# A change to a kernel

A Trainium2 kernel in raw Bass. Each change is traced through the code before it is run; then its result is given, and at the end why.

## The inputs

The reference program's inputs, by name, type and shape:

~~~text
L0_attn_x: float32 [8, 512, 128]
L0_attn_params: float32 [16, 36]
L0_attn_Wv: float32 [128, 128]
L0_attn_bv: float32 [128]
L0_attn_Wo: float32 [128, 128]
L0_attn_bo: float32 [128]
L0_ffn_ln1_w: float32 [2, 128]
L0_ffn_ln1_b: float32 [2, 128]
L0_ffn_ln2_w: float32 [2, 128]
L0_ffn_ln2_b: float32 [2, 128]
L0_ffn_wq: float32 [2, 128, 128]
L0_ffn_wk: float32 [2, 128, 128]
L0_ffn_wv: float32 [2, 128, 128]
L0_ffn_wo: float32 [2, 128, 128]
L0_ffn_bq: float32 [2, 128]
L0_ffn_bk: float32 [2, 128]
L0_ffn_bv: float32 [2, 128]
L0_ffn_bo: float32 [2, 128]
L0_ffn_gate_w: float32 [2, 128, 8]
L0_ffn_gate_b: float32 [2, 8]
L0_ffn_e_w1: float32 [2, 8, 128, 512]
L0_ffn_e_b1: float32 [2, 8, 512]
L0_ffn_e_w2: float32 [2, 8, 512, 128]
L0_ffn_e_b2: float32 [2, 8, 128]
L0_c: float32 [8, 128]
L0_wmod: float32 [128, 768]
~~~

## The kernel

This version passes the check below. Parts that the changes do not touch are left out, as marked.

~~~python
from contextlib import ExitStack
import concourse.bass as bass
from concourse import mybir
F32 = mybir.dt.float32
BF16 = mybir.dt.bfloat16
U32 = mybir.dt.uint32
I32 = mybir.dt.int32
ALU = mybir.AluOpType
ACT = mybir.ActivationFunctionType
AX_X = mybir.AxisListType.X
P = 128
EPS = 1e-5
NEG = -1e30
E_CONST = 2.718281828459045
class Phase:
    def __init__(self, s, first_batch, causal, own_k, stream, wq, wk, wv, bq, bk, bv, hw, hb, n):
        self.s, self.first_batch, self.causal, self.own_k, self.stream = s, first_batch, causal, own_k, stream
        self.wq, self.wk, self.wv, self.bq, self.bk, self.bv = wq, wk, wv, bq, bk, bv
# ... lines 19 to 23 left out
def adaln_block(nc, x_in, params, Wv, bv, Wo, bo, ln1_w, ln1_b, ln2_w, ln2_b, wq, wk, wv, wo, bq, bk, bv2, bo2,
                gate_w, gate_b, e_w1, e_b1, e_w2, e_b2, c_in, wmod, out):
    NB, S, D = x_in.shape
    H = params.shape[0]
    HD = D // H
    TC = S // P
    E = gate_w.shape[2]
    FF = e_w1.shape[3]
    FC = FF // P
    L = gate_w.shape[0]
    HG = 4
    G = H // HG
    PAIRS = H // 2
    STEPS = G * TC
    UNITS = STEPS * HG
    LAG = 8
    SCALE = float(HD) ** -0.5
    assert D == P and HD == 8 and NB == 8 and STEPS == 16 and E == 8 and L == 2
    Q_PARTS = (0, 0, 0, 1, 1, 2)
    K_PARTS = (0, 1, 2, 0, 1, 0)
# ... lines 44 to 50 stand in the diff
            return ctx.enter_context(nc.sbuf_tensor(name, shape, dt))
        def psum(name, shape=(P, 512), dt=F32):
            return ctx.enter_context(nc.psum_tensor(name, list(shape), dt))
        def sem(name):
            return ctx.enter_context(nc.semaphore(name))
        xr = sb("xr", [P, NB * S])
        yr = sb("yr", [P, NB * S])
        ident = sb("ident", [P, P])
        identb = sb("identb", [P, P], BF16)
        mask_q = sb("mask_q", [P, S])
        head_sel = sb("head_sel", [P, 36])
        ones8 = sb("ones8", [E, P])
        blockdiag = sb("blockdiag", [P, H])
        iota8 = sb("iota8", [P, E])
        minus_half = sb("minus_half", [P, NB * TC])
        e_const = sb("e_const", [P, TC])
# ... lines 67 to 72 stand in the diff
        gate_sb = sb("gate_sb", [P, L, E])
        wq_sb = sb("wq_sb", [P, L, P])
        wk_sb = sb("wk_sb", [P, L, P])
        wv_sb = sb("wv_sb", [P, L, P])
        wo_sb = sb("wo_sb", [P, L, P])
        w_outer = sb("w_outer", [P, 2, P])
        wo_gated = sb("wo_gated", [P, P])
        tril_rows = sb("tril_rows", [P, HD])
        tril_block = sb("tril_block", [P, P])
        w1_sb = sb("w1_sb", [P, E, FF])
# ... lines 83 to 87 left out
        condT = sb("condT", [P, NB])
        mod_cols = sb("mod_cols", [P, 2, NB])
# ... lines 90 to 95 left out
        hT = sb("hT", [P, S])
        q_f = sb("q_f", [P, S])
        k_f = sb("k_f", [P, S])
        q_parts = sb("q_parts", [P, 3, S], BF16)
        k_parts = sb("k_parts", [P, 3, S], BF16)
        stacks = sb("stacks", [P, 6, PAIRS, S], BF16)
        Qs = [[stacks[:, 2 * n + a] for a in range(2)] for n in range(2)]
        Ks = [stacks[:, 4 + n] for n in range(2)]
        Vt = [sb(f"Vt{n}", [P, TC, H, 32]) for n in range(2)]
        CAUSAL_AT = [HG * sum(S - P * j for j in range(c)) for c in range(TC + 1)]
        work_all = sb("work", [P, CAUSAL_AT[TC]])
        work = work_all[:, 0:2 * HG * S].rearrange("p (n s) -> p n s", s=S)
        def probs(ph, step):
            c = step % TC
            if ph.causal:
                return work_all[:, CAUSAL_AT[c]:CAUSAL_AT[c + 1]].rearrange("p (h s) -> p h s", h=HG)
            return work[:, step % 2 * HG:(step % 2 + 1) * HG, :]
        flat = work_all
        wmod_sb = flat[:, 0:6 * P]
        w_raw = flat[:, 6 * P:8 * P].rearrange("p (n d) -> p n d", n=2)
        batch_row = flat[0:NB, 8 * P:16 * P].rearrange("p (b d) -> p b d", b=NB)
# ... lines 117 to 122 stand in the diff
        av_sb = [sb(f"av_sb{n}", [P, S]) for n in range(2)]
        recip = sb("recip", [P, TC, HG])
        y_sb = sb("y_sb", [P, TC, P])
        yT = sb("yT", [P, S])
        bias_gated = sb("bias_gated", [P, P])
        stats2 = sb("stats2", [P, TC, 6])
        mean_var2 = sb("mean_var2", [P, TC, 2])
        var_eps2 = sb("var_eps2", [P, TC])
        rstd2 = sb("rstd2", [P, TC])
        hid = [work[:, n * FC:(n + 1) * FC, :] for n in range(2)]
# ... lines 133 to 145 left out
        mv_all = sb("mv_all", [P, NB * TC, 2])
        ve_all = sb("ve_all", [P, NB * TC])
        rstd_all = sb("rstd_all", [P, NB * TC])
        hsum = sb("hsum", [P, NB])
        seq_both = sb("seq_both", [NB, 2, NB, 2])
        seqB = sb("seqB", [P, 2 * NB])
        seq_idx = sb("seq_idx", [P, 2 * NB], I32)
        NSLOT = 4
        w1_slot = [w1_sb[:, n, :] for n in range(NSLOT)]
        w2_slot = [w2_sb[:, n, :, :] for n in range(NSLOT)]
# ... lines 156 to 163 stand in the diff
        HB = banks[0:4]
# ... lines 165 to 172 stand in the diff
        s_x = sem("x_loaded")
        s_w = sem("expert_weights_loaded")
        s_pool0 = sem("pool_setup_chain")
        s_const = sem("constants_built")
        s_dve0 = sem("dve_setup_chain")
        s_pe0 = sem("pe_setup")
        s_act0 = sem("act_setup")
        s_own_pool = sem("pool_own")
        s_own_dve = sem("dve_own")
        s_own_sp = sem("sp_own")
        def attention_names(tag, more=()):
            names = ("stats_done", "rstd_chain", "xn_ready", "xT_ready", "hT_ready", "q_proj", "k_proj", "v_proj",
                     "qf_ready", "q_copied", "kf_ready", "k_copied", "q_split_chain", "k_split_chain", "q_split",
                     "k_split", "q_stacked", "k_stacked", "q_spilled", "k_spilled", "v_ready", "scores_q", "max_done", "max_T", "shift_half",
                     "shift_split", "shift_copied", "shift_rows0", "shift_rows1", "scores_k", "exp_done", "masked", "av_done", "av_copied", "heads_sel",
                     "recip_done", "y_ready", "yT_done", "yT_copied", "out_proj", "bias_added", "residual_done",
                     "mv_chain") + more
            return {n: sem(f"{tag}_{n}") for n in names}
        outer = Phase(attention_names("o", ("wo_gated", "bias_gated", "stats2_done", "tail_chain", "tail_normed",
                                                       "tail_scaled", "tail_done", "mv2_chain")), first_batch=0, causal=False, own_k=False, stream=xr,
                      wq=tril_block[:, :], wk=None, wv=w_outer[:, 0, :], bq=None, bk=None, bv=cols[:, BV:BV + 1],
                      hw=None, hb=None, n=None)
# ... lines 195 to 201 stand in the diff
            "gap_ready", "gap_exp", "gate_chain", "combine_ready", "combine_T", "combineT_copied", "b2_ready",
            "b2_added", "hidden", "gelu_done", "expert_out", "accumulated")}
        seq = {n: sem(f"s_{n}") for n in (
            "mv_chain", "aggregated", "rstd_chain", "rstd_ready", "xn_ready", "xT_ready", "hT_ready", "logits_ready", "gate_chain",
            "gap_ready", "gap_exp", "both_ready", "both_B", "picked", "loaded0", "loaded1", "loaded2", "loaded3", "hidden", "gelu_done", "expert_out",
            "b2_added", "accumulated", "gated", "added", "stored")}
        seq_loaded = [seq["loaded0"], seq["loaded1"], seq["loaded2"], seq["loaded3"]]
        SLOT_DMAS = 4
        def rows_shifted(ph, g):
            return (ph.s["shift_rows0"], ph.s["shift_rows1"])[g % 2]
        def tokens(stream, b, c=None):
            if c is None:
                return stream[:, bass.ds(b * S, S)].rearrange("p (c d) -> p c d", c=TC)
            return stream[:, bass.ds(b * S + c * P, P)]
        def batches(eng, ph, body):
            n = ph.first_batch
            body(n, 0, False, True, True)
            with eng.Fori(0, (NB - 2) // 2) as j:
                body(j * 2 + (n + 1), 1, True, True, True)
                body(j * 2 + (n + 2), 0, True, True, True)
            body(n + NB - 1, 1, True, True, False)
            body(n + NB, 0, True, False, False)
        def second_pass(i, q, prev, cur, k, lag):
            if k < lag:
# ... lines 226 to 232 stand in the diff
            return banks[first_banks(ph) + u % (5 - first_banks(ph))]
        def weigh_lag(ph):
            return LAG + 2 if ph.causal else LAG + 1
        def select_step(ph):
            return weigh_lag(ph) - LAG
        def first_width(ph, c):
            return (c + 1) * P if ph.causal else S
        def second_low(ph, c):
            return c * P if ph.causal else 0
        block = ctx.enter_context(nc.Block())
        @block.sync
        def _(sp):
            def load(dst, src, **kw):
                sp.dma_start(dst, src, **kw).then_inc(s_ld, 16)
            def load_x(b, s):
                sp.dma_start(xr[:, b * S:(b + 1) * S].rearrange("p (c d) -> p c d", c=TC),
                             x_in[b].rearrange("(c p) d -> p c d", p=P)).then_inc(s, 16)
            load_x(0, s_x0)
            load(cond[:, :], c_in)
            load(wmod_sb[:, :], wmod)
            load(w_raw[:, 0, :], Wv)
            load(w_raw[:, 1, :], Wo)
            sp.wait_ge(s_const, 1)
            for r in range(HD):
                load(tril_rows[r::HD, 0:r + 1],
                     params[:, r * (r + 1) // 2:r * (r + 1) // 2 + r + 1], allow_slow_non_contiguous=(r == 0))
            for n, v in enumerate((ln1_w, ln1_b, ln2_w, ln2_b, bq, bk)):
                load(rows[2 * n:2 * n + 2, :], v)
            load(rows[B1:BV, :], e_b1.rearrange("l e (f p) -> (l e f) p", p=P))
            load(rows[BV:BV + 1, :], bv.unsqueeze(0))
            load(rows[BV + 1:NROW, :], bv2)
            load(bias_row[:, 0, :], bo.partition_broadcast(P))
            for n in range(L):
# ... lines 266 to 273 stand in the diff
            for b in range(1, NB):
# ... lines 275 to 302 stand in the diff
                for n in range(HG):
                    sp.dma_start(Qs[q][n % 2][SHIFT_ROW:SHIFT_ROW + 2, 2 * g + n // 2, :], shift[g % 2][n::HG, :]).then_inc(rows_shifted(ph, g), 16)
            def attention(ph):
                n = ph.first_batch
                spill_q(ph, n)
                spill_k(ph, n)
                stack_q(ph, n, 0)
                stack_k(ph, n, 0)
                def body(i, q, prev, cur, nxt):
# ... lines 312 to 327 left out
                batches(sp, ph, body)
# ... lines 329 to 331 left out
            sp.wait_ge(seq["picked"], 1)
            def fill_slots(j):
                for slot in range(NSLOT):
                    n = j * NSLOT + slot
                    sp.sem_inc(s_own_sp, 1)
                    e = sp.value_load(seq_idx[0:1, bass.ds(n, 1)], min_val=0, max_val=E - 1)
                    wait(sp, seq["accumulated"], n - NSLOT + 1)
                    sp.wait_ge(seq["picked"], 1)
                    for dst, src in (
                        (w1_slot[slot], e_w1[1, bass.ds(e, 1), :, :].rearrange("o d f -> (o d) f")),
                        (w2_slot[slot], e_w2[1, bass.ds(e, 1), :, :].rearrange("o (f p) d -> p (o f) d", p=P)),
                        (b1_slot[slot][:, :], cols[:, bass.ds(e * FC + (B1 + E * FC), FC)]),
                        (b2_slot[slot], e_b2[1, bass.ds(e, 1), :].rearrange("o d -> (o d)").partition_broadcast(P)),
                    ):
                        sp.dma_start(dst, src).then_inc(seq_loaded[slot], 16)
            fill_slots(0)
            with sp.Fori(1, NB // 2) as j:
                fill_slots(j)
        @block.gpsimd
        def _(pool):
            chain = [0]
            def link(ins):
                chain[0] += 1
                ins.then_inc(s_pool0, 1)
                pool.wait_ge(s_pool0, chain[0])
            link(pool.memset(tril_rows[:, :], 0.0))
            pool.memset(ones8[:, :], 1.0).then_inc(s_const, 1)
            for t in (ident, identb, mask_q, head_sel, batch_row):
                link(pool.memset(t[:], 0.0))
            link(pool.memset(blockdiag[:, :], 1.0))
            def select(t, pattern, op, fill, base, mult):
                link(pool.affine_select(out=t, in_=t, compare_op=op, fill=fill, base=base, pattern=pattern,
                                        channel_multiplier=mult))
            select(ident[:, :], [[-1, P]], ALU.not_equal, 1.0, 0, 1)
            select(blockdiag[:, :], [[-HD, H]], ALU.is_ge, 0.0, 0, 1)
            select(blockdiag[:, :], [[HD, H]], ALU.is_ge, 0.0, HD - 1, -1)
            select(batch_row[:, :, :], [[-1, NB], [0, P]], ALU.not_equal, 1.0, 0, 1)
            select(identb[:, :], [[-1, P]], ALU.not_equal, 1.0, 0, 1)
            select(mask_q[:, S - P:S], [[-1, P]], ALU.is_ge, NEG, 0, 1)
            select(head_sel[:, 0:32].rearrange("p (j d) -> p j d", j=HG), [[-32, HG], [-1, HD]], ALU.not_equal, 1.0, 0, 1)
            select(head_sel[:, 32:36], [[-32, HG]], ALU.not_equal, 1.0, -HD, 1)
            link(pool.memset(minus_half[:, :], -0.5))
            link(pool.memset(e_const[:, :], E_CONST))
            link(pool.memset(wo_gated[:, :], 0.0))
# ... lines 376 to 379 left out
            pool.wait_ge(s_dve0, DVE_SETUP)
            def wait(eng, sem_, value):
# ... lines 382 to 386 left out
                eng.sem_inc(s_own_pool, 1)
            def normalise(piece, dst, src, mv, s_stats, s_chain, done, ve, rs, n):
                if piece == 0:
                    wait(pool, s_stats, n + 1)
                    pool.tensor_scalar(ve[:, :], mv[:, :, 1], EPS, None, ALU.add).then_inc(s_chain, 1)
                    wait(pool, s_chain, n * 3 + 1)
                    pool.tensor_tensor(rs[:, :], ve[:, :], minus_half[:, 0:TC], ALU.pow).then_inc(s_chain, 1)
                elif piece == 1:
                    pool.tensor_tensor(dst, src, mv[:, :, 0:1].to_broadcast([P, TC, P]), ALU.subtract).then_inc(s_chain, 1)
                else:
                    wait(pool, s_chain, n * 3 + 3)
                    pool.tensor_tensor(dst, dst, rs[:, :].unsqueeze(2).to_broadcast([P, TC, P]), ALU.mult).then_inc(done, 1)
            def split(piece, full, parts, s_full, s_high, s_chain, done, b):
                if piece == 0:
                    wait(pool, s_full, b + 1)
                    wait(pool, s_high, b + 1)
                    pool.tensor_tensor(full[:, :], full[:, :], parts[:, 0, :], ALU.subtract).then_inc(s_chain, 1)
                elif piece == 1:
                    wait(pool, s_chain, b * 2 + 1)
                    pool.tensor_scalar(parts[:, 1, :], full[:, :], 1.0, None, ALU.mult).then_inc(s_chain, 1)
                else:
                    wait(pool, s_chain, b * 2 + 2)
                    pool.tensor_tensor(parts[:, 2, :], full[:, :], parts[:, 1, :], ALU.subtract).then_inc(done, 1)
            def attention(ph):
# ... lines 411 to 416 left out
                def bias(b, q):
# ... lines 418 to 428 left out
                    pool.tensor_tensor(t, t, row.unsqueeze(1).to_broadcast([P, TC, P]), ALU.add).then_inc(s["bias_added"], 1)
# ... lines 430 to 433 left out
                def tail(b):
# ... lines 435 to 439 left out
                    pool.tensor_tensor(t, t, modB[:, bass.ds(b, 1), 2, :].to_broadcast([P, TC, P]), ALU.mult)\
                        .then_inc(s["tail_scaled"], 1)
                    wait(pool, s["tail_scaled"], b + 1)
                    pool.tensor_tensor(t, t, modB[:, bass.ds(b, 1), 1, :].to_broadcast([P, TC, P]), ALU.add)\
                        .then_inc(s["tail_done"], 1)
                def split_q(b, piece):
                    split(piece, q_f, q_parts, s["qf_ready"], s["q_copied"], s["q_split_chain"], s["q_split"], b)
                def split_k(b, piece):
                    split(piece, k_f, k_parts, s["kf_ready"], s["k_copied"], s["k_split_chain"], s["k_split"], b)
                def mask(b, step):
                    wait(pool, s["exp_done"], b * UNITS + (step + 1) * HG)
# ... lines 451 to 457 left out
                for piece in range(3 if ph.own_k else 0):
                    split_k(ph.first_batch, piece)
                def body(i, q, prev, cur, nxt):
                    for k in range(STEPS):
                        b, _, step, on = second_pass(i, q, prev, cur, k, LAG)
                        if on and ph.causal:
# ... lines 464 to 470 left out
                        if 8 <= k < 11 and nxt and ph.own_k:
# ... lines 472 to 498 left out
            pool.tensor_scalar(ve_all[:, :], mv_all[:, :, 1], EPS, None, ALU.add).then_inc(seq["rstd_chain"], 1)
# ... lines 500 to 503 left out
            def finish(b):
                wait(pool, seq["accumulated"], b * 2 + 2)
                t = tokens(yr, b)
                pool.tensor_tensor(t, t, modB[:, bass.ds(b, 1), 3, :].to_broadcast([P, TC, P]), ALU.mult)\
# ... lines 508 to 510 left out
                wait(pool, seq["stored"], b * 16)
                pool.tensor_tensor(o, t, tokens(xr, b), ALU.add).then_inc(seq["added"], 1)
                wait(pool, seq["added"], b + 1)
                pool.dma_start(out[bass.ds(b, 1), :, :].rearrange("o (c p) d -> p (o c) d", p=P), o).then_inc(seq["stored"], 16)
            finish(0)
            with pool.Fori(1, NB) as b:
                finish(b)
            wait(pool, seq["stored"], NB * 16)
        @block.scalar
        def _(act):
# ... lines 521 to 530 stand in the diff
                s = ph.s
                def copy_hT(b):
                    act.wait_ge(s["xT_ready"], b + 1)
                    wait(act, s["v_proj"], b)
                    if ph is outer:
                        sc = mod_cols[:, 1, bass.ds(b, 1)]
                        bi = mod_cols[:, 0, bass.ds(b, 1)]
                    else:
                        sc, bi = ph.hw, ph.hb
                    act.activation(hT[:, :], MB[:, :], ACT.Identity, bias=bi, scale=sc).then_inc(s["hT_ready"], 1)
                def copy_proj(b, bank, full, parts, bias, s_proj, s_full, s_high, s_split, done):
                    act.wait_ge(s_proj, b + 1)
                    wait(act, s_split, b)
                    for sem_, n in done:
# ... lines 545 to 548 left out
                    act.activation(parts[:, 0, :], bank[:, :], fn, **kw).then_inc(s_high, 1)
                def copy_q(b):
                    done = [(s["q_stacked"], 16 * STACK_DMAS)] + ([] if ph.own_k else [(s["k_stacked"], 16 * STACK_DMAS)])
                    copy_proj(b, MA, q_f, q_parts, ph.bq, s["q_proj"], s["qf_ready"], s["q_copied"], s["q_split"], done)
                def copy_k(b):
                    copy_proj(b, MB, k_f, k_parts, ph.bk, s["k_proj"], s["kf_ready"], s["k_copied"], s["k_split"],
                              [(s["k_stacked"], 16 * STACK_DMAS)])
                def exp(b, step, n):
                    u = step * HG + n
                    act.wait_ge(s["scores_k"], b * UNITS + u + 1)
                    wait(act, s["av_done"], b * STEPS + step + 1 - (TC if ph.causal else 2))
                    w = S - second_low(ph, step % TC)
# ... lines 561 to 565 left out
                def copy_v(b, q):
                    act.wait_ge(s["v_proj"], b + 1)
                    wait(act, s["av_done"], (b - 1) * STEPS)
                    act.activation(Vt[q][:, :, :, 0:HD].rearrange("p c h d -> p (c h) d"),
                                   MA[:, :].rearrange("p (n d) -> p n d", d=HD), ACT.Copy).then_inc(s["v_ready"], 1)
                def copy_yT(b):
                    act.wait_ge(s["yT_done"], b + 1)
                    act.activation(yT[:, :], MB[:, :], ACT.Identity, bias=ph.bv).then_inc(s["yT_copied"], 1)
                copy_hT(ph.first_batch)
                copy_q(ph.first_batch)
                if ph.own_k:
# ... lines 577 to 579 left out
                def body(i, q, prev, cur, nxt):
                    for k in range(STEPS):
# ... lines 582 to 592 left out
                        if k == 5 and nxt and ph.own_k:
# ... lines 594 to 603 left out
            def tok_hT(b):
                act.wait_ge(tok["xT_ready"], b + 1)
                wait(act, tok["hidden"], b * E * FC)
                act.activation(hT[:, :], MA[:, :], ACT.Identity, bias=cols[:, LN2B:LN2B + 1],
                               scale=cols[:, LN2W:LN2W + 1]).then_inc(tok["hT_ready"], 1)
            def tok_experts(b):
                for e in range(E):
                    for f in range(FC):
# ... lines 612 to 615 left out
                        act.activation(hid[e % 2][:, f, :], HB[f][:, :], ACT.Gelu,
                                       bias=cols[:, B1 + u:B1 + u + 1]).then_inc(tok["gelu_done"], 1)
# ... lines 618 to 627 left out
            for b in range(NB):
                act.wait_ge(seq["xT_ready"], b + 1)
                act.activation(hT_all[:, b * S:(b + 1) * S], (MA, MB)[b % 2][:, :], ACT.Identity, bias=cols[:, LN2B + 1:LN2B + 2],
                               scale=cols[:, LN2W + 1:LN2W + 2], accum_out=hsum[:, b:b + 1]).then_inc(seq["hT_ready"], 1)
# ... lines 632 to 637 left out
                        act.wait_ge(seq["hidden"], n * FC + f + 1)
                        act.activation(hid[slot % 2][:, f, :], HB[f][:, :], ACT.Gelu,
                                       bias=b1_slot[slot][:, f:f + 1]).then_inc(seq["gelu_done"], 1)
            seq_experts(0)
            with act.Fori(1, NB // 2) as j:
                seq_experts(j)
        @block.vector
        def _(dve):
            chain = [0]
            def link(ins):
# ... lines 648 to 653 stand in the diff
            for n in range(2):
                link(dve.memset(stacks[:, 2 * n:2 * n + 2], 0.0))
                link(dve.memset(Ks[n][:], 1.0))
            dve.wait_ge(s_ld, ALL_SMALL)
            dve.wait_ge(s_act0, 1)
            link(dve.tensor_scalar(cond_b[:, :], cond_a[:, :], 1.0, None, ALU.add))
            link(dve.reciprocal(cond_a[:, :], cond_b[:, :]))
# ... lines 661 to 678 stand in the diff
                link(dve.tensor_scalar(mod_tmp[:, n, :], src, 0.0, 2.0, ALU.is_ge, ALU.mult))
                link(dve.tensor_scalar(mod_tmp2[:, n, :], src, -1.0, None, ALU.mult))
                link(dve.scalar_tensor_tensor(mod_tmp2[:, n, :], src, 0.25, mod_tmp2[:, n, :], ALU.max, ALU.max))
                link(dve.scalar_tensor_tensor(mod_row[:, 3 * n, :], mod_tmp[:, n, :], 1.0, mod_tmp2[:, n, :],
                                              ALU.subtract, ALU.mult))
            link(dve.tensor_scalar(mod_row[:, 2, :], mod_row[:, 2, :], 1.0, None, ALU.add))
            assert chain[0] == DVE_MODROW
            dve.wait_ge(s_act0, 3 + NB)
            link(dve.memset(denom[:, :], 1.0))
            assert chain[0] == DVE_SETUP
            def settled(sem_, value):
                dve.wait_ge(sem_, value)
                dve.sem_inc(s_own_dve, 1)
            def statistics(stream, b, st, mv, s_chain, done, n):
                if not (isinstance(n, int) and n == 0):
                    settled(done, n)
                for c in range(TC):
                    ins = dve.bn_stats(st[:, c, :], tokens(stream, b, c))
                ins.then_inc(s_chain, 1)
                settled(s_chain, n + 1)
                for c in range(TC):
                    ins = dve.bn_aggr(mv[:, c, :], st[:, c, :])
                ins.then_inc(done, 1)
            def attention(ph):
                s = ph.s
                def stats_of(b):
                    if ph is outer:
                        if isinstance(b, int) and b == 0:
                            dve.wait_ge(s_x0, 16)
                        else:
                            dve.wait_ge(s_x, 16 * (NB - 1))
                    wait(dve, s["xn_ready"], b)
# ... lines 711 to 719 stand in the diff
                        dve.tensor_tensor_reduce(bank_q(ph, v)[:, 0:w], bank_q(ph, v)[:, 0:w], mask_q[:, S - w:S], 1.0, NEG,
                                                 ALU.add, ALU.max, row_max[:, v:v + 1]).then_inc(s["max_done"], 1)
                    else:
                        dve.tensor_reduce(row_max[:, v:v + 1], bank_q(ph, v)[:, 0:w], AX_X, ALU.max)\
                            .then_inc(s["max_done"], 1)
                def split_max(b, g):
                    m = b * G + g
                    dve.wait_ge(s["max_done"], b * UNITS + 16 * (g + 1))
                    wait(dve, s["max_T"], m - 1)
# ... lines 729 to 734 left out
                def copy_shift(b, g):
                    dve.wait_ge(s["max_T"], b * G + g + 1)
                    wait(dve, rows_shifted(ph, g), (b * (G // 2) + g // 2) * (16 * SHIFT_DMAS))
                    dve.tensor_copy(shift[g % 2][:, :], MA[:, :].bitcast(BF16)[0:2 * HG, 0:S]).then_inc(s["shift_copied"], 1)
                def normalise_heads(b, g):
                    dve.wait_ge(s["heads_sel"], b * G + g + 1)
                    m = MB[:, 0:TC * 36].rearrange("p (c n) -> p c n", c=TC)
# ... lines 742 to 745 left out
                    dve.tensor_tensor(y_sb[:, :, 32 * g:32 * g + 32].rearrange("p c (h d) -> p c h d", d=HD),
                                      m[:, :, 0:32].rearrange("p c (h d) -> p c h d", d=HD),
                                      recip[:, :, :].unsqueeze(3).to_broadcast([P, TC, HG, HD]), ALU.mult)\
                        .then_inc(s["y_ready"], 1)
                def residual(b):
# ... lines 751 to 753 left out
                    dve.tensor_tensor(t, MA[:, :].rearrange("p (c d) -> p c d", c=TC), t, ALU.add)\
# ... lines 755 to 789 left out
            def top_two(lg, t8, ti, tif, gp, s_chain, n0, rows_, nc_):
                dve.sem_inc(s_own_dve, 1)
# ... lines 792 to 800 left out
            def tok_gate_a(b):
                dve.wait_ge(tok["logits_ready"], b + 1)
                lg = logits[:, :, :]
                dve.tensor_tensor(lg, MB[:, 0:TC * E].rearrange("p (c e) -> p c e", c=TC),
                                  gate_bias[:, 0, :].unsqueeze(1).to_broadcast([P, TC, E]), ALU.add)\
# ... lines 806 to 809 left out
            def tok_gate_b(b):
                s_, n = tok["gate_chain"], [b * GC + 2 * TC]
                def step(ins):
                    n[0] = n[0] + 1
                    ins.then_inc(s_, 1)
# ... lines 815 to 818 left out
                step(dve.tensor_scalar(denom[:, :], gap_exp[:, :], 1.0, None, ALU.add))
                step(dve.reciprocal(weight[:, :, 0], denom[:, :]))
                step(dve.tensor_tensor(weight[:, :, 1], weight[:, :, 0], gap_exp[:, :], ALU.mult))
                for m in range(2):
                    step(dve.tensor_tensor(pick[m][:, :, :], iota8[:, :].unsqueeze(1).to_broadcast([P, TC, E]),
                                           top_idxf[:, :, m:m + 1].to_broadcast([P, TC, E]), ALU.is_equal))
                    step(dve.tensor_tensor(pick[2 + m][:, :, :], pick[m][:, :, :],
                                           weight[:, :, m:m + 1].to_broadcast([P, TC, E]), ALU.mult))
                wait(dve, tok["combine_T"], b)
                wait(dve, tok["accumulated"], b * E)
                dve.tensor_tensor(combine[:, :, :], pick[2][:, :, :], pick[3][:, :, :], ALU.add)\
                    .then_inc(tok["combine_ready"], 1)
                dve.wait_ge(tok["combine_ready"], b + 1)
            def tok_combineT(b):
                dve.wait_ge(tok["combine_T"], b + 1)
                wait(dve, tok["b2_ready"], b)
                dve.tensor_copy(combineT[:, :], MA[0:E, :]).then_inc(tok["combineT_copied"], 1)
            def tok_b2(b):
# ... lines 837 to 839 left out
                dve.tensor_tensor(t, MB[:, :].rearrange("p (c d) -> p c d", c=TC), t, ALU.add).then_inc(tok["b2_added"], 1)
            def tok_accumulate(b, e):
# ... lines 842 to 846 left out
                for c in range(TC):
                    t = tokens(yr, b, c)
                    ins = dve.scalar_tensor_tensor(t, YB[e % 2][:, c * P:(c + 1) * P], combine[:, c, e:e + 1], t,
                                                   ALU.mult, ALU.add)
                ins.then_inc(tok["accumulated"], 1)
# ... lines 852 to 880 left out
            for b in range(NB):
                wait(dve, seq["xT_ready"], b - 1)
                for c in range(TC):
                    n = b * TC + c
                    ins = dve.tensor_scalar(seq_xn[b % 2][:, c, :], yr[:, n * P:(n + 1) * P], mv_all[:, n, 0:1],
                                            rstd_all[:, n:n + 1], ALU.subtract, ALU.mult)
                ins.then_inc(seq["xn_ready"], 1)
            dve.wait_ge(seq["logits_ready"], 1)
            lg = logits[0:NB, 0:1, :]
            dve.scalar_tensor_tensor(logits[0:NB, 0, :], MA[0:NB, 0:E], 1.0 / S, gate_bias[0:NB, 1, :], ALU.mult, ALU.add)\
# ... lines 891 to 899 left out
            dve.tensor_scalar(denom[0:NB, 0:1], gap_exp[0:NB, 0:1], 1.0, None, ALU.add).then_inc(seq["gate_chain"], 1)
# ... lines 901 to 906 left out
            for m, src in enumerate((weight, top_idxf)):
                dve.tensor_tensor(seq_both[:, m, :, :], src[0:NB, 0, :].unsqueeze(1).to_broadcast([NB, NB, 2]),
                                  ident[0:NB, 0:NB].unsqueeze(2).to_broadcast([NB, NB, 2]), ALU.mult).then_inc(seq["both_ready"], 1)
            dve.wait_ge(seq["both_B"], 1)
            dve.tensor_copy(seq_idx[0:1, :], MB[0:1, 2 * NB:4 * NB]).then_inc(seq["picked"], 1)
            dve.tensor_copy(seqB[:, :], MB[:, 0:2 * NB]).then_inc(seq["gate_chain"], 1)
            dve.wait_ge(seq["gate_chain"], 8)
            def seq_apply(j):
                for slot in range(NSLOT):
# ... lines 916 to 920 left out
                    for c in range(TC):
                        t = tokens(yr, b, c)
                        ins = dve.scalar_tensor_tensor(t, b2_slot[slot][:, :], w, t, ALU.mult, ALU.add)
                    ins.then_inc(seq["b2_added"], 1)
                    dve.wait_ge(seq["b2_added"], n + 1)
                    dve.wait_ge(seq["expert_out"], n + 1)
                    for c in range(TC):
                        t = tokens(yr, b, c)
                        ins = dve.scalar_tensor_tensor(t, YB[slot % 2][:, c * P:(c + 1) * P], w, t, ALU.mult, ALU.add)
                    ins.then_inc(seq["accumulated"], 1)
            seq_apply(0)
            with dve.Fori(1, NB // 2) as j:
                seq_apply(j)
        @block.tensor
        def _(pe):
            pe.wait_ge(s_ld, ALL_SMALL)
            pe.wait_ge(s_const, 2)
            pe.wait_ge(s_dve0, DVE_SILU)
            pe.transpose(MA[:, 0:NB], cond_b[:, :], ident[0:NB, 0:NB]).then_inc(s_pe0, 1)
            pe.transpose(MB[:, 0:NROW], rows[:, :], ident[0:NROW, 0:NROW]).then_inc(s_pe0, 1)
# ... lines 941 to 950 stand in the diff
            pe.matmul(MB[0:NB, :], condT[:, :], wmod_sb[:, 2 * P:6 * P], start=True, stop=True).then_inc(s_pe0, 1)
            pe.wait_ge(s_dve0, DVE_MODROW)
            for b in range(NB):
                if b >= 2:
                    pe.wait_ge(s_act0, 3 + b - 1)
                pe.matmul((MA, MB)[b % 2][:, :], batch_row[:, b, :], mod_row[:, :, :].rearrange("b a d -> b (a d)"),
                          start=True, stop=True).then_inc(s_pe0, 1)
            pe.wait_ge(s_dve0, DVE_SETUP)
            def transposed(bank, src, chunks=TC, rows_=P):
                for c in range(chunks):
                    ins = pe.transpose(bank[0:rows_, c * P:(c + 1) * P], src[:, c, :], ident[:, :])
                return ins
            def attention(ph):
# ... lines 964 to 967 left out
                def max_T(b, g):
                    take("A")
                    pe.wait_ge(s["shift_split"], b * G + g + 1)
                    for c in range(TC):
                        ins = pe.transpose(MA[:, :].bitcast(BF16)[0:2 * HG, c * P:(c + 1) * P],
                                           shift_tok[g % 2][:, c, :, :].rearrange("p a h -> p (a h)"), identb[:, :])
                    ins.then_inc(s["max_T"], 1)
                    freed["A"] = (s["shift_copied"], b * G + g + 1)
                def normed_T(b):
                    take("B")
                    pe.wait_ge(s["xn_ready"], b + 1)
                    transposed(MB, xn).then_inc(s["xT_ready"], 1)
                    freed["B"] = (s["hT_ready"], b + 1)
                def project_q(b):
                    take("A")
                    pe.wait_ge(s["hT_ready"], b + 1)
                    pe.matmul(MA[:, :], ph.wq, hT[:, :], start=True, stop=True).then_inc(s["q_proj"], 1)
                    freed["A"] = (s["q_copied"], b + 1)
                def project_k(b):
                    take("B")
                    pe.wait_ge(s["hT_ready"], b + 1)
                    pe.matmul(MB[:, :], ph.wk, hT[:, :], start=True, stop=True).then_inc(s["k_proj"], 1)
                    freed["B"] = (s["k_copied"], b + 1)
                def project_v(b):
                    take("A")
                    pe.wait_ge(s["hT_ready"], b + 1)
                    for c in range(TC):
                        ins = pe.matmul(MA[:, c * P:(c + 1) * P], hT[:, c * P:(c + 1) * P], ph.wv, start=True, stop=True)
                    ins.then_inc(s["v_proj"], 1)
                    freed["A"] = (s["v_ready"], b + 1)
                def select_heads(b, g):
                    take("B")
                    pe.wait_ge(s["av_copied"], b * G + g + 1)
                    for c in range(TC):
                        ins = pe.matmul(MB[:, c * 36:(c + 1) * 36], av_sb[g % 2][:, c * P:(c + 1) * P], head_sel[:, :],
                                        start=True, stop=True)
                    ins.then_inc(s["heads_sel"], 1)
                    freed["B"] = (s["y_ready"], b * G + g + 1)
                def heads_T(b):
                    take("B")
                    pe.wait_ge(s["y_ready"], b * G + G)
                    transposed(MB, y_sb).then_inc(s["yT_done"], 1)
                    freed["B"] = (s["yT_copied"], b + 1)
                def project_out(b, q):
# ... lines 1012 to 1018 left out
                    for c in range(TC):
                        ins = pe.matmul(MA[:, c * P:(c + 1) * P], yT[:, c * P:(c + 1) * P], w, start=True, stop=True)
                    ins.then_inc(s["out_proj"], 1)
                    freed["A"] = (s["residual_done"], b + 1)
                def first(i, q, k, n):
# ... lines 1024 to 1026 left out
                    if v == 0:
                        pe.wait_ge(s["q_stacked"], (i + 1) * (16 * STACK_DMAS))
                        pe.wait_ge(s["k_stacked"], (i + 1) * (16 * STACK_DMAS))
                    wait(pe, s["max_done"], i * UNITS + max(0, v + 1 - first_banks(ph)))
                    pe.matmul(bank_q(ph, v)[:, 0:w], Qs[q][h % 2][0:SHIFT_ROW, h // 2, c * P:(c + 1) * P],
                              Ks[q][0:SHIFT_ROW, h // 2, 0:w], start=True, stop=True).then_inc(s["scores_q"], 1)
                def second(b, q, step, n):
# ... lines 1034 to 1038 left out
                    wait(pe, s["exp_done"], b * UNITS + max(0, u + 1 - (5 - first_banks(ph))))
                    pe.matmul(bank_k(ph, u)[:, 0:S - lo], Ks[q][:, h // 2, c * P:(c + 1) * P],
                              Qs[q][h % 2][:, h // 2, lo:S], start=True, stop=True).then_inc(s["scores_k"], 1)
                def weigh(b, q, step):
                    g, c = step // TC, step % TC
                    lo = second_low(ph, c)
                    pe.wait_ge(s["exp_done"], b * UNITS + (step + 1) * HG)
                    if ph.causal:
# ... lines 1047 to 1051 left out
                    for n in range(HG):
                        ins = pe.matmul(AV[32 * n:32 * n + 32, lo:S], Vt[q][:, c, g * HG + n, :],
                                        probs(ph, step)[:, n, :], start=(c == 0), stop=(c == TC - 1))
                    ins.then_inc(s["av_done"], 1)
# ... lines 1056 to 1058 left out
                if ph.own_k:
# ... lines 1060 to 1062 left out
                def body(i, q, prev, cur, nxt):
# ... lines 1064 to 1066 left out
                    for k in range(STEPS):
# ... lines 1068 to 1087 left out
                        if k == 5 and nxt and ph.own_k:
# ... lines 1089 to 1103 left out
            def tok_normed_T(b):
                pe.wait_ge(tok["xn_ready"], b + 1)
                wait(pe, tok["combineT_copied"], b)
                transposed(MA, xn).then_inc(tok["xT_ready"], 1)
            def tok_logits(b):
                pe.wait_ge(tok["hT_ready"], b + 1)
                wait(pe, tok["b2_added"], b)
                for c in range(TC):
                    ins = pe.matmul(MB[:, c * E:(c + 1) * E], hT[:, c * P:(c + 1) * P], gate_sb[:, 0, :],
                                    start=True, stop=True)
                ins.then_inc(tok["logits_ready"], 1)
# ... lines 1115 to 1118 left out
            def expert_down(sems, n, par, w2):
                pe.wait_ge(sems["gelu_done"], n * FC + FC)
                wait(pe, sems["accumulated"], n - 1)
                for c in range(TC):
                    for f in range(FC):
                        ins = pe.matmul(YB[par][:, c * P:(c + 1) * P], hid[par][:, f, c * P:(c + 1) * P], w2[:, f, :],
                                        start=(f == 0), stop=(f == FC - 1))
                ins.then_inc(sems["expert_out"], 1)
            def tok_body(i, prev, nxt):
                for e in range(E):
# ... lines 1129 to 1131 left out
                    if e == 1:
                        pe.wait_ge(tok["combine_ready"], i + 1)
                        transposed(MA, combine, rows_=E).then_inc(tok["combine_T"], 1)
                    if e == 2:
                        pe.wait_ge(tok["combineT_copied"], i + 1)
                        pe.wait_ge(tok["logits_copied"], i + 1)
                        for c in range(TC):
                            ins = pe.matmul(MB[:, c * P:(c + 1) * P], combineT[:, c * P:(c + 1) * P], b2_sb[:, :],
                                            start=True, stop=True)
                        ins.then_inc(tok["b2_ready"], 1)
# ... lines 1142 to 1159 left out
            for b in range(NB):
                pe.wait_ge(seq["xn_ready"], b + 1)
                wait(pe, seq["hT_ready"], b - 1)
                transposed((MA, MB)[b % 2], seq_xn[b % 2]).then_inc(seq["xT_ready"], 1)
            pe.wait_ge(seq["hT_ready"], NB)
            pe.matmul(MA[0:NB, 0:E], hsum[:, :], gate_sb[:, 1, :], start=True, stop=True).then_inc(seq["logits_ready"], 1)
            pe.wait_ge(seq["both_ready"], 2)
            pe.matmul(MB[:, 0:4 * NB], ones8[:, :], seq_both[:, :, :, :].rearrange("p m b k -> p (m b k)"),
                      start=True, stop=True).then_inc(seq["both_B"], 1)
            def seq_body(j):
                for slot in range(NSLOT):
                    n = j * NSLOT + slot
                    pe.wait_ge(seq_loaded[slot], (j + 1) * (16 * SLOT_DMAS))
                    expert_up(seq, n, w1_slot[slot], hT_all[:, bass.ds((j * 2 + slot // 2) * S, S)])
# ... lines 1174 to 1184 left out
def kernel(**inputs):
# ... lines 1186 to 1191 left out
    for name in _INS:
        a = _np.ascontiguousarray(inputs[name])
        arrays[f"in_{name}_dram"] = a
        args.append(nc.dram_tensor(f"in_{name}_dram", a.shape, _mybir.dt.from_np(a.dtype), kind="ExternalInput").ap())
    for i, (shape, dtype) in enumerate(_OUTS):
        dt = _mybir.dt.from_np(_np.dtype(dtype))
        args.append(nc.dram_tensor(f"out_{i}_dram", shape, dt, kind="ExternalOutput").ap())
# ... lines 1199 to 1202 left out
~~~

## The check

Each version is built for the chip and then run in the instruction-level simulator with its race detector on. The run must end, and the outputs must be finite and agree with the reference within bounds. A version can fail by a data race, a semaphore race, a deadlock, NaN or inf, wrong values, a read of memory that it has not written, or a refusal by the build. The simulator fills memory that was never written with NaN and refuses most reads of bytes that still belong to an earlier tile. The race detector takes semaphore waits and drains, with what follows from them, as order. Queue order serves between TensorE's matmuls and transposes, except in the row-tile case below; on another engine it does not order a compute instruction's write after an earlier compute instruction's read, whatever the distance. It also counts as data races, when nothing orders them, two engines on one PSUM bank and 32-partition quadrant, reads included; two matmuls from different row tiles of one tiling mode into one bank and quadrant; and two Pool instructions in which different Q7 cores both read or both write the same 16 partitions, the cores being counted from each operand's start partition. A wait on an engine's compute instruction covers its earlier compute instructions. Most reads of SBUF or PSUM bytes last written under another tensor's name are refused, padding included.

## Change 1, to the kernel above

~~~diff
--- before.py
+++ after.py
@@ -44,7 +44,10 @@
     NPROD = len(Q_PARTS)
     KROWS = NPROD * HD
     SHIFT_ROW = 64 + KROWS
-    STACK_DMAS = NPROD * 2
+    Q_RUNS = ((0, 0, 3, True), (3, 1, 2, True), (5, 2, 1, False))
+    K_RUNS = ((0, 0, 3, False), (3, 0, 2, False), (5, 0, 1, False))
+    SPILL_DMAS = 2 * len(Q_RUNS)
+    STACK_DMAS = 2
     SHIFT_DMAS = 4
     with ExitStack() as ctx:
         def sb(name, shape, dt=F32):
@@ -67,6 +70,7 @@
         NROW = 12 + 2 * E * FC + 1 + L
         rows = sb("rows", [NROW, P])
         cols = sb("cols", [P, NROW])
+        cols_regrouped = sb("cols_regrouped", [P, NROW])
         LN1W, LN1B, LN2W, LN2B, BQ, BK, B1, BV = 0, 2, 4, 6, 8, 10, 12, NROW - 1 - L
         bias_row = sb("bias_row", [P, 1 + L, P])
         gate_bias = sb("gate_bias", [P, L, E])
@@ -117,6 +121,9 @@
         mod_row = flat[0:NB, 16 * P:20 * P].rearrange("p (n d) -> p n d", n=4)
         mod_tmp = flat[0:NB, 20 * P:22 * P].rearrange("p (n d) -> p n d", n=2)
         mod_tmp2 = flat[0:NB, 22 * P:24 * P].rearrange("p (n d) -> p n d", n=2)
+        wqk_raw = flat[:, 24 * P:28 * P].rearrange("p (n d) -> p n d", n=4)
+        tril_raw = flat[:, 28 * P:29 * P]
+        rows_regrouped = flat[0:NROW, 29 * P:30 * P]
         row_max = sb("row_max", [P, UNITS])
         shift_tok = [sb(f"shift_tok{n}", [P, TC, 2, HG], BF16) for n in range(2)]
         shift = [sb(f"shift{n}", [2 * HG, S], BF16) for n in range(2)]
@@ -156,8 +163,8 @@
         b1_slot = [sb(f"b1_slot{n}", [P, FC]) for n in range(NSLOT)]
         b2_slot = [Vt[0][:, 0, 4 * n:4 * n + 4, :].rearrange("p h d -> p (h d)") for n in range(NSLOT)]
         hT_all = stacks[:, 0:2].rearrange("p a b s -> p (a b s)").bitcast(F32)
-        q_dram = nc.dram_tensor("q_parts_dram", [P, 3, S], BF16, kind="Internal").ap()
-        k_dram = nc.dram_tensor("k_parts_dram", [P, 3, S], BF16, kind="Internal").ap()
+        q_dram = nc.dram_tensor("q_parts_dram", [2, NPROD, P // 2, S], BF16, kind="Internal").ap()
+        k_dram = nc.dram_tensor("k_parts_dram", [2, NPROD, P // 2, S], BF16, kind="Internal").ap()
         banks = [psum(f"bank{n}") for n in range(8)]
         AV = banks[5]
         MA, MB = banks[6], banks[7]
@@ -165,8 +172,8 @@
         YB = banks[4:6]
         ALL_SMALL = 16 * (4 + HD + 9 + 1 + 2 * L + 6)
         DVE_SILU = 2 * len(Vt) + 2 * len(Ks) + 3
-        DVE_CONDT = DVE_SILU + 2
-        DVE_MODROW = DVE_CONDT + 13
+        DVE_CONDT = DVE_SILU + 8
+        DVE_MODROW = DVE_CONDT + 14
         DVE_SETUP = DVE_MODROW + 1
         s_ld = sem("small_loaded")
         s_x0 = sem("x_first_loaded")
@@ -195,7 +202,7 @@
         layer_sems = attention_names("l")
         layer = [Phase(layer_sems, first_batch=n * NB, causal=True, own_k=True, stream=yr,
                        wq=wq_sb[:, n, :], wk=wk_sb[:, n, :], wv=wv_sb[:, n, :],
-                       bq=cols[:, BQ + n:BQ + n + 1], bk=cols[:, BK + n:BK + n + 1], bv=cols[:, BV + 1 + n:BV + 2 + n],
+                       bq=cols_regrouped[:, BQ + n:BQ + n + 1], bk=cols_regrouped[:, BK + n:BK + n + 1], bv=cols[:, BV + 1 + n:BV + 2 + n],
                        hw=cols[:, LN1W + n:LN1W + n + 1], hb=cols[:, LN1B + n:LN1B + n + 1], n=n) for n in range(2)]
         tok = {n: sem(f"t_{n}") for n in (
             "stats_done", "mv_chain", "rstd_chain", "xn_ready", "xT_ready", "hT_ready", "logits_ready", "logits_copied",
@@ -226,7 +233,7 @@
                 return i - 1, 1 - q, k + STEPS - lag, prev
             return i, q, k - lag, cur
         def first_banks(ph):
-            return 2 if ph.causal else 3
+            return 3
         def bank_q(ph, v):
             return banks[v % first_banks(ph)]
         def bank_k(ph, u):
@@ -266,8 +273,8 @@
                 load(bias_row[:, 1 + n, :], bo2[n].partition_broadcast(P))
                 load(gate_bias[:, n, :], gate_b[n].partition_broadcast(P))
             load(gate_sb[:, :, :], gate_w.rearrange("l d e -> d l e"))
-            load(wq_sb[:, :, :], wq.rearrange("l d e -> d l e"))
-            load(wk_sb[:, :, :], wk.rearrange("l d e -> d l e"))
+            load(wqk_raw[:, 0:L, :], wq.rearrange("l d e -> d l e"))
+            load(wqk_raw[:, L:2 * L, :], wk.rearrange("l d e -> d l e"))
             load(wv_sb[:, :, :], wv.rearrange("l d e -> d l e"))
             load(wo_sb[:, :, :], wo.rearrange("l d e -> d l e"))
             load(b2_sb[:, :], e_b2[0])
@@ -275,28 +282,35 @@
                 load_x(b, s_x)
             sp.dma_start(w1_sb[:, :, :], e_w1[0].rearrange("e d f -> d e f")).then_inc(s_w, 16)
             sp.dma_start(w2_sb[:, :, :, :], e_w2[0].rearrange("e (f p) d -> p e f d", p=P)).then_inc(s_w, 16)
-            def stack(ph, b, dst, dram, order, spilled, done):
-                sp.wait_ge(spilled, (b + 1) * 16)
+            def spill(ph, b, parts, dram, runs, split, spilled):
+                sp.wait_ge(split, b + 1)
+                sp.sem_inc(s_own_sp, 1)
+                for a in range(2):
+                    half = slice(64 * a, 64 * (a + 1))
+                    for place, part, n, same in runs:
+                        if same:
+                            src = parts[half, part:part + 1, :].to_broadcast([64, n, S])
+                        else:
+                            src = parts[half, part:part + n, :]
+                        sp.dma_start(dram[a, place:place + n].rearrange("r c n -> c r n"), src).then_inc(spilled, 16)
+            def stack(ph, b, dst, dram, spilled, done):
+                sp.wait_ge(spilled, (b + 1) * (16 * SPILL_DMAS))
                 sp.sem_inc(s_own_sp, 1)
                 wait(sp, ph.s["scores_k"], (b - 1) * UNITS)
-                heads = dram.rearrange("(p a d) r n -> a r d p n", a=2, d=HD)
                 for a in range(2):
-                    for r, part in enumerate(order):
-                        sp.dma_start(dst[a][64 * a + HD * r:64 * a + HD * (r + 1), :, :], heads[a, part]).then_inc(done, 16)
+                    sp.dma_start(dst[a][64 * a:64 * a + KROWS, :, :],
+                                 dram[a].rearrange("r (d p) n -> (r d) p n", d=HD)).then_inc(done, 16)
             def spill_q(ph, b):
-                sp.wait_ge(ph.s["q_split"], b + 1)
-                sp.dma_start(q_dram, q_parts[:, :, :]).then_inc(ph.s["q_spilled"], 16)
+                spill(ph, b, q_parts, q_dram, Q_RUNS, ph.s["q_split"], ph.s["q_spilled"])
             def spill_k(ph, b):
                 if ph.own_k:
-                    sp.wait_ge(ph.s["k_split"], b + 1)
-                    sp.dma_start(k_dram, k_parts[:, :, :]).then_inc(ph.s["k_spilled"], 16)
+                    spill(ph, b, k_parts, k_dram, K_RUNS, ph.s["k_split"], ph.s["k_spilled"])
+                else:
+                    spill(ph, b, q_parts, k_dram, K_RUNS, ph.s["q_split"], ph.s["k_spilled"])
             def stack_q(ph, b, q):
-                stack(ph, b, Qs[q], q_dram, Q_PARTS, ph.s["q_spilled"], ph.s["q_stacked"])
+                stack(ph, b, Qs[q], q_dram, ph.s["q_spilled"], ph.s["q_stacked"])
             def stack_k(ph, b, q):
-                if ph.own_k:
-                    stack(ph, b, [Ks[q]] * 2, k_dram, K_PARTS, ph.s["k_spilled"], ph.s["k_stacked"])
-                else:
-                    stack(ph, b, [Ks[q]] * 2, q_dram, K_PARTS, ph.s["q_spilled"], ph.s["k_stacked"])
+                stack(ph, b, [Ks[q]] * 2, k_dram, ph.s["k_spilled"], ph.s["k_stacked"])
             def shift_rows(ph, b, q, g):
                 sp.wait_ge(ph.s["shift_copied"], b * G + g + 1)
                 sp.sem_inc(s_own_sp, 1)
@@ -521,10 +535,10 @@
             act.wait_ge(s_ld, ALL_SMALL)
             act.activation(cond_a[:, :], cond[:, :], ACT.Exp, scale=-1.0).then_inc(s_act0, 1)
             for n in range(2):
-                act.wait_ge(s_pe0, 3 + n)
+                act.wait_ge(s_pe0, 3 + 2 * n)
                 act.activation(w_outer[:, n, :], (MA, MB)[n][:, 0:P], ACT.Copy).then_inc(s_act0, 1)
             for b in range(NB):
-                act.wait_ge(s_pe0, 7 + b)
+                act.wait_ge(s_pe0, 8 + b)
                 act.activation(modB[:, b, :, :].rearrange("p a d -> p (a d)"), (MA, MB)[b % 2][:, :], ACT.Copy)\
                     .then_inc(s_act0, 1)
             def attention(ph):
@@ -648,6 +662,9 @@
                 chain[0] += 1
                 ins.then_inc(s_dve0, 1)
                 dve.wait_ge(s_dve0, chain[0])
+            def regroup(dst, src):
+                return dve.tensor_copy(dst.rearrange("x (a d p) -> x p a d", a=2, d=HD),
+                                       src.rearrange("x (p a d) -> x p a d", a=2, d=HD))
             for t in Vt:
                 link(dve.memset(t[:], 0.0))
                 link(dve.memset(t[:, :, :, HD:HD + 1], 1.0))
@@ -661,18 +678,24 @@
             link(dve.tensor_tensor(cond_b[:, :], cond_a[:, :], cond[:, :], ALU.mult))
             assert chain[0] == DVE_SILU
             dve.wait_ge(s_const, 2)
-            link(dve.tensor_tensor(tril_block[:, :].rearrange("p (h j) -> p h j", h=H),
+            link(dve.tensor_tensor(tril_raw.rearrange("p (h j) -> p h j", h=H),
                                    tril_rows[:, :].unsqueeze(1).to_broadcast([P, H, HD]),
                                    blockdiag[:, :].unsqueeze(2).to_broadcast([P, H, HD]), ALU.mult))
             dve.wait_ge(s_pe0, 1)
             link(dve.tensor_copy(condT[:, :], MA[:, 0:NB]))
+            for dst, src in ((tril_block[:, :], tril_raw), (rows_regrouped, rows[:, :]),
+                             (wq_sb[:, 0, :], wqk_raw[:, 0, :]), (wq_sb[:, 1, :], wqk_raw[:, 1, :]),
+                             (wk_sb[:, 0, :], wqk_raw[:, 2, :]), (wk_sb[:, 1, :], wqk_raw[:, 3, :])):
+                link(regroup(dst, src))
             assert chain[0] == DVE_CONDT
             dve.wait_ge(s_pe0, 2)
             link(dve.tensor_copy(cols[:, :], MB[:, 0:NROW]))
-            dve.wait_ge(s_pe0, 5)
-            link(dve.tensor_copy(mod_cols[:, 0, :], MA[:, 256:256 + NB]))
-            link(dve.tensor_scalar(mod_cols[:, 1, :], MA[:, 256 + NB:256 + 2 * NB], 1.0, None, ALU.add))
+            dve.wait_ge(s_pe0, 4)
+            link(dve.tensor_copy(cols_regrouped[:, :], MB[:, 256:256 + NROW]))
             dve.wait_ge(s_pe0, 6)
+            link(dve.tensor_copy(mod_cols[:, 0, :], MA[:, 384:384 + NB]))
+            link(dve.tensor_scalar(mod_cols[:, 1, :], MA[:, 384 + NB:384 + 2 * NB], 1.0, None, ALU.add))
+            dve.wait_ge(s_pe0, 7)
             link(dve.tensor_copy(mod_row[:, 1:3, :].rearrange("b a d -> b (a d)"), MB[0:NB, P:3 * P]))
             for n in range(2):
                 src = MB[0:NB, 0:P] if n == 0 else MB[0:NB, 3 * P:4 * P]
@@ -711,9 +734,9 @@
                     statistics(ph.stream, b - ph.first_batch, stats, mean_var, s["mv_chain"], s["stats_done"], b)
                 def maxima(i, k, n):
                     v = k * HG + n
-                    dve.wait_ge(s["scores_q"], i * UNITS + v + 1)
                     if v % 16 == 0:
                         wait(dve, s["shift_split"], i * G + k // TC - G + 1)
+                    dve.wait_ge(s["scores_q"], i * UNITS + v + 1)
                     w = first_width(ph, k % TC)
                     if ph.causal:
                         dve.sem_inc(s_own_dve, 1)
@@ -941,10 +964,12 @@
             pe.wait_ge(s_dve0, DVE_CONDT)
             pe.transpose(MA[:, 0:P], w_raw[:, 0, :], ident[:, :]).then_inc(s_pe0, 1)
             pe.wait_ge(s_dve0, DVE_CONDT + 1)
+            pe.transpose(MB[:, 256:256 + NROW], rows_regrouped, ident[0:NROW, 0:NROW]).then_inc(s_pe0, 1)
+            pe.wait_ge(s_dve0, DVE_CONDT + 2)
             pe.transpose(MB[:, 0:P], w_raw[:, 1, :], ident[:, :]).then_inc(s_pe0, 1)
             pe.wait_ge(s_act0, 2)
             for m in range(2):
-                ins = pe.matmul(MA[:, 256 + m * NB:256 + (m + 1) * NB], wmod_sb[:, m * P:(m + 1) * P], condT[:, :],
+                ins = pe.matmul(MA[:, 384 + m * NB:384 + (m + 1) * NB], wmod_sb[:, m * P:(m + 1) * P], condT[:, :],
                                 start=True, stop=True)
             ins.then_inc(s_pe0, 1)
             pe.wait_ge(s_act0, 3)
~~~

### Trace

1. Hunks in order.
- `Q_RUNS`, `K_RUNS`, `SPILL_DMAS = 6`; `STACK_DMAS` 12 to 2.
- New SBUF tensor `cols_regrouped`.
- New views of `flat`: `wqk_raw`, `tril_raw`, `rows_regrouped`, columns 24P to 30P.
- `q_dram`, `k_dram` become [2, 6, 64, S].
- `DVE_CONDT`, `DVE_MODROW` offsets.
- Layer biases read `cols_regrouped`.
- `first_banks` is 3 in causal phases.
- `wq`, `wk` load into `wqk_raw`.
- `spill` and `stack` rewritten; semaphores `q_spilled`, `k_spilled`, `q_stacked`, `k_stacked`.
- ScalarE waits on `s_pe0`.
- `regroup`; VectorE setup chain; `mod_cols` source at MA 384.
- Two waits swapped in `maxima`.
- New transpose into `MB[:, 256:256 + NROW]`; matmul at MA 384.

2. Sizes. S = 512, since a bank of 512 columns feeds `hT`; TC = 4, G = 4, H = 16, PAIRS = 8, KROWS = 48, `SHIFT_ROW` = 112. `CAUSAL_AT[TC]` = 4·(512+384+256+128) = 5120 columns, and 30P = 3840 lies inside. FC = FF // P = 512 // 128 = 4. `rows` has NROW ≤ 128 partitions, so 256+NROW ≤ 384. `cols_regrouped` adds at most 512 bytes a partition; the total cannot be formed.

3. Chain counts. `DVE_SILU` = 4+4+3 = 11. Then come `tril_raw`, `condT` and six regroups, 8 links, matching `DVE_SILU + 8`. After `DVE_CONDT` come `cols` (+1), `cols_regrouped` (+2), two `mod_cols`, the `mod_row` copy, 2·4 links and the final add: 14. Both asserts hold. The load count is unchanged, so `ALL_SMALL` stands.

4. `s_pe0` numbering. 1 `cond_b` transpose, 2 `rows`, 3 Wv into MA, 4 `rows_regrouped` into MB 256, 5 Wo into MB 0, 6 the MA 384 matmuls, 7 the `mod_row` matmul, 8+b batch b. ScalarE waits 3 and 5 for n = 0, 1, then 8+b; VectorE waits 4, 6, 7. Each value names the intended producer.

5. Do two engines meet on MA or MB? The Trainium skill, "PSUM — Partial Sum Buffer", says two engines on one bank and quadrant collide even at disjoint columns.
- MB: write 2, VectorE read (+1); write 4 follows `pe.wait_ge(s_dve0, DVE_CONDT + 1)`; its read is +2; write 5 follows `pe.wait_ge(s_dve0, DVE_CONDT + 2)`. ScalarE reads after 5, so after +2. Write 7 follows `pe.wait_ge(s_act0, 3)`.
- MA: write 3 follows `DVE_CONDT`, past the `condT` read. Write 6 follows `s_act0` 2, the ScalarE read. VectorE reads after 6, columns 384 to 400, just written. The batch matmuls follow `DVE_MODROW`.
Every pair has a wait between its members.

6. First writers. `wqk_raw` is loaded on `s_ld`, and VectorE waits `ALL_SMALL` before regrouping. It lies apart from `batch_row` (8P to 16P), which Pool clears. `tril_raw` is written two links before its regroup. `rows_regrouped` is written whole from `rows`, before `DVE_CONDT`. `wq_sb`, `wk_sb`, `tril_block` are written before `pe.wait_ge(s_dve0, DVE_SETUP)`. Later `probs` writes over `flat` come from exps that follow TensorE work after that wait. ScalarE reads `cols_regrouped` after `q_proj`, also behind `DVE_SETUP`. `regroup` has fp32 SBUF operands, partition in dim 0 and three free dims (8, 2, 8), with no overlap.

7. Layout. Old column p·16+a·8+d moves to a·64+d·8+p. As the stationary operand's column, it becomes the output partition of `project_q`; the bias rows are permuted alike, and `tril_block` is permuted on columns only, leaving the contraction order matching `hT`. The spill puts partition 64a+c at `dram[a, r, c]` with c = d·8+p. `"r (d p) n -> (r d) p n"` gives row r·8+d, pair p: steps 64S and 8S merge since 8·8S = 64S. That equals the old destination row `64 * a + HD * r + d`. `Q_RUNS` expands to 0,0,0,1,1,2 and `K_RUNS` to 0,1,2,0,1,0, which are `Q_PARTS` and `K_PARTS`. The step-0 source is permitted: the Trainium skill, "DMA: Bandwidth & Descriptors", allows a repeating source. Destinations (places 0-2, 3-4, 5) are disjoint and cover all six.

8. Spill and stack semaphores. A spill adds 6·16 = 96; `stack` waits (b+1)·96, so 96, 192, and 768 at b = 7. A stack adds 32, and TensorE waits `(i + 1) * (16 * STACK_DMAS)` = 32, 64. Could spill b+1 fill the count of b? It is issued after `stack` b has passed its wait on the same queue, so no. Does spill b+1 overwrite the DRAM that stack b still reads? `q_split` b+1 follows `q_copied` b+1, and `copy_q` lists `q_stacked` and, for the outer phase, `k_stacked` in `done`. In the outer phase `q_parts` is now also read by `spill_k`; `k_stacked` follows `k_spilled`, which covers that read and `k_dram`. The lines that form the wait value from `done` are left out, as is the SP loop body.

9. Banks with `first_banks` = 3 in causal phases. `bank_q` is banks[v % 3]; `bank_k` is banks[3 + u % 2]. `first` waits `max_done` ≥ i·64 + max(0, v−2): for v = 3, unit 0 on bank 0 is reduced. At v = 0 all 64 of the prior batch are required, covering the wrap (v = 63 used bank 0). `second` waits i·64 + max(0, u−1), so u = 2 follows exp 0 on bank 3. The two sets are disjoint and bank 5 stays `AV`. VectorE waits on TensorE's `scores_q` before its in-place write of the bank, and the next matmul there waits on `max_done`.

10. The `maxima` swap. Before, the `shift_split` wait sat between the `scores_q` wait and the reduce. For v % 16 = 0 it guards `row_max[:, v]` against the `split_max` read of group m−4: value i·4+g−3, so 1 at i = 1, g = 0. The producer is earlier in VectorE's own stream, so either order is met without a cycle. Could a different increment meet it? With the wait now ahead of `scores_q`, the increment of group m−1 may still be in flight, but it comes from the same in-order VectorE queue, after the one counted. The body of `wait` is left out. Both waits still precede the write. A bare wait with no printed `sem_inc` between it and the reduce now ends the sequence in the outer phase; `dve.wait_ge(s["scores_q"], ...)` directly ahead of `tensor_reduce` orders that read.

11. Does the deeper first-pass lead deadlock? `first` now needs fewer maxima (v−2 for v−1), a weaker wait. `second` needs more exps: u−1 for u−2. Exp u−2 waits `scores_k` u−1, issued earlier, and `av_done` ≥ step+1−4 in causal phases. `weigh_lag` is LAG+2, so `weigh` trails `second` by two steps, and the required step−4 is already issued. In its own wait Pool's `mask` depends only on `exp_done`; the Pool work ahead of it in the queue can hold it too. No cycle appears.

12. Forecast. Counts, numbering, layout and bank waits all close on printed lines. The riskiest new accesses are the transpose into `MB[:, 256:256 + NROW]` and the Wo transpose behind it, closed by `pe.wait_ge(s_dve0, DVE_CONDT + 1)` and `pe.wait_ge(s_dve0, DVE_CONDT + 2)`. Next are the spill DMAs, whose reuse of DRAM rests on the `done` lists. Residual risk lies in SBUF space, a build refusal of the broadcast source, and the unprinted loop bodies. The version is expected to pass.

Verdict before the run: it passes the check (chance of passing: 77 in 100).

### Result

The version passed the check.

## Why change 1 passed

A near version failed with a data race:

~~~text
PsumBankConflict: PSUM bank conflict (core 0): DVE READ(bank6) and the earlier PE WRITE(bank6) both use PSUM bank 6, partitions 0-31, and nothing orders them: the earlier instruction is PE instruction #4 and engine DVE is only synchronized with PE instructions through #3.
Prior Instruction I-11658 :  PE Matmult out=[dt.float32@bank6_set:[[512, 128], [1, 128]]] in=[dt.float32@ident_set:[[128, 128], [1, 128]], dt.float32@work_set+768:[[5120, 128], [1, 128]]] start_tensor_calc=True stop_tensor_calc=True is_transpose=True tile_size=(128, 128) tile_position=(0, 0)  update:S[pe_setup]++1
[cut]
~~~

From that version to this one:

~~~diff
--- before.py
+++ after.py
@@ -536,5 +536,5 @@
             act.activation(cond_a[:, :], cond[:, :], ACT.Exp, scale=-1.0).then_inc(s_act0, 1)
             for n in range(2):
-                act.wait_ge(s_pe0, 4 + n)
+                act.wait_ge(s_pe0, 3 + 2 * n)
                 act.activation(w_outer[:, n, :], (MA, MB)[n][:, 0:P], ACT.Copy).then_inc(s_act0, 1)
             for b in range(NB):
@@ -691,6 +691,6 @@
             dve.wait_ge(s_pe0, 2)
             link(dve.tensor_copy(cols[:, :], MB[:, 0:NROW]))
-            dve.wait_ge(s_pe0, 3)
-            link(dve.tensor_copy(cols_regrouped[:, :], MA[:, 256:256 + NROW]))
+            dve.wait_ge(s_pe0, 4)
+            link(dve.tensor_copy(cols_regrouped[:, :], MB[:, 256:256 + NROW]))
             dve.wait_ge(s_pe0, 6)
             link(dve.tensor_copy(mod_cols[:, 0, :], MA[:, 384:384 + NB]))
@@ -963,7 +963,8 @@
             pe.transpose(MB[:, 0:NROW], rows[:, :], ident[0:NROW, 0:NROW]).then_inc(s_pe0, 1)
             pe.wait_ge(s_dve0, DVE_CONDT)
-            pe.transpose(MA[:, 256:256 + NROW], rows_regrouped, ident[0:NROW, 0:NROW]).then_inc(s_pe0, 1)
             pe.transpose(MA[:, 0:P], w_raw[:, 0, :], ident[:, :]).then_inc(s_pe0, 1)
             pe.wait_ge(s_dve0, DVE_CONDT + 1)
+            pe.transpose(MB[:, 256:256 + NROW], rows_regrouped, ident[0:NROW, 0:NROW]).then_inc(s_pe0, 1)
+            pe.wait_ge(s_dve0, DVE_CONDT + 2)
             pe.transpose(MB[:, 0:P], w_raw[:, 1, :], ident[:, :]).then_inc(s_pe0, 1)
             pe.wait_ge(s_act0, 2)
~~~

The riskiest place is the setup sequence, where a new transpose and its copy share a PSUM bank with other setup work. The rule comes from the message and agrees with the Trainium skill, "PSUM — Partial Sum Buffer": two engines on one bank and quadrant collide even at disjoint columns.

The near version transposed `rows_regrouped` into `MA[:, 256:256 + NROW]` as TensorE instruction #3. It then issued `pe.transpose(MA[:, 0:P], w_raw[:, 0, :], ident[:, :])` as #4 with no wait between them. The message names #4: bank6 is MA, and `work_set+768` is column 6P, where `w_raw` starts. The VectorE reader is cut from the message. The message still fixes it: VectorE is synchronized through #3, and the only VectorE read of MA at that point is the copy into `cols_regrouped`, which waited only `dve.wait_ge(s_pe0, 3)`.

The passing version moves that transpose to MB and orders every access there. `pe.wait_ge(s_dve0, DVE_CONDT + 1)` puts it after the `cols` read. `dve.wait_ge(s_pe0, 4)` puts the copy after it. `pe.wait_ge(s_dve0, DVE_CONDT + 2)` holds the `MB[:, 0:P]` transpose until the copy ends; dropping only that wait is not run.

The blamed MA transpose remains and is safe: VectorE's `condT` read precedes `DVE_CONDT`, and its next MA read follows `dve.wait_ge(s_pe0, 6)`.

On a chip. No chip run of this version is shown, and a pass in the simulator leaves that open.

The trace in hindsight. Step 5 decided it: it ordered the MA and MB accesses by bank and named `DVE_CONDT + 2`. The counts 11, 8, 14, 96 and 32 recount correctly, and the message confirms the 5120 columns of step 2.

Steps 8, 10 and 11 rested on left-out lines. Step 8 needed the wait values formed from `done` and the order of spills and stacks in the SP loop body. Step 10 needed the producer of `shift_split` and the body of `wait`. Step 11 needed the TensorE loop order, and its "depends only on `exp_done`" covers a `mask` body that is partly left out.

The result settles, for the build and the simulator, SBUF space, the broadcast DMA source, DRAM reuse between spill and stack, and the new bank lead.

To carry over. When a change adds a transpose or matmul into a PSUM bank that setup code already uses, list every access to that bank in order, whatever the columns. Check that the next TensorE write waits for the new reader, as well as the reader for its producer.
